# A change to a kernel

A Trainium2 kernel in raw Bass. Each change is traced through the code before it is run; then its result is given, and at the end why.

## The inputs

From the reference program:

~~~python
kernel_name = 'mk_flamingo_gated_d2_seqx_r4_9062c3'
~~~

The reference program's inputs, by name, type and shape:

~~~text
x: float32 [4, 512, 512]
ctx_1024: float32 [4, 512, 256]
g_xattn: float32 [2]
g_ffn: float32 [2]
L0_xattn_in_proj_w: float32 [512, 256]
L0_xattn_conv_w: float32 [512, 4]
L0_xattn_conv_b: float32 [512]
L0_xattn_x_proj_w: float32 [48, 512]
L0_xattn_dt_proj_w: float32 [512, 16]
L0_xattn_dt_proj_b: float32 [512]
L0_xattn_A_log: float32 [512, 16]
L0_xattn_D: float32 [512]
L0_ffn_gate_w: float32 [8, 512]
L0_ffn_w1: float32 [8, 512, 2048]
L0_ffn_b1: float32 [8, 2048]
L0_ffn_w2: float32 [8, 2048, 512]
L0_ffn_b2: float32 [8, 512]
L1_xattn_in_proj_w: float32 [512, 256]
L1_xattn_conv_w: float32 [512, 1, 4]
L1_xattn_conv_b: float32 [512]
L1_xattn_x_proj_w: float32 [48, 512]
L1_xattn_dt_proj_w: float32 [512, 16]
L1_xattn_dt_proj_b: float32 [512]
L1_xattn_A_log: float32 [512, 16]
L1_xattn_D: float32 [512]
L1_ffn_W1: float32 [2048, 512]
L1_ffn_W2: float32 [512, 2048]
L1_ffn_W3: float32 [2048, 512]
~~~

## The kernel

This version passes the check below. Parts that the changes do not touch are left out, as marked.

~~~python
from contextlib import ExitStack
import numpy as np
import concourse.bass as bass
from concourse import mybir
P = 128
NB, L, DM = 4, 512, 512
DC, DI, DS, DR, TAPS = 256, 512, 16, 16, 4
E, F = 8, 2048
ET = DI // P
TT = L // P
TILES = NB * TT
NC = 4
CH = DS // NC
KC = DC // P
KD = DM // P
FG = 512
FT = FG // P
NG = F // FG
HB = NB // 2
HTOK = HB * L
HTILES = HTOK // P
P_W, P_CB, P_DB, P_D, P_AL = 0, TAPS, TAPS + 1, TAPS + 2, TAPS + 3
NPAR = TAPS + 3 + DS
EPS = 1e-5
S_X, S_W, S_H = 256.0, 256.0, 64.0
N_SCALE = float(S_W / np.sqrt(F))
# ... lines 27 to 29 left out
ALU = mybir.AluOpType
ACT = mybir.ActivationFunctionType
AX = mybir.AxisListType
class Chain:
    def __init__(self, eng, sem):
        self.eng, self.sem, self.base, self.n, self.outer = eng, sem, 0, 0, []
    def step(self, ins):
        ins.then_inc(self.sem, 1)
        self.n += 1
    def join(self):
        self.eng.wait_ge(self.sem, self.base + self.n)
    def link(self, ins):
        self.step(ins)
        self.join()
    def enter(self, i, per):
        self.outer.append((self.base, self.n))
        self.base, self.n = self.base + self.n + i * per, 0
    def leave(self, per, count):
        assert self.n == per, f"the body marks {self.n}, not {per}"
        self.base, self.n = self.outer.pop()
        self.n += per * count
def build(nc, d):
    ctx = ExitStack()
    sb = lambda name, shape, dt=F32: ctx.enter_context(nc.sbuf_tensor(name, shape, dt))
    sem = lambda name: ctx.enter_context(nc.semaphore(name))
    bank = [ctx.enter_context(nc.psum_tensor(f"bank{i}", [P, 512], F32)) for i in range(8)]
# ... lines 56 to 63 left out
    par = [sb(f"par{l}", [P, ET, NPAR]) for l in range(2)]
# ... lines 65 to 84 left out
    onec = sb("onec", [P, 1])
# ... lines 86 to 93 left out
    l4, q4 = dA[:, 0], dA[:, 1]
    hd = pool[:, 10432:10432 + P]
    bcf = bc[:, :, :, :].rearrange("p a n t -> p (a n t)")
    wv = v(bcf, 0, 16 * DM, "p (h d) -> p h d", h=16)
    wz = v(bcf, 16 * DM, 16 * DM, "p (h d) -> p h d", h=16)
    zg = v(pt[:, :, :, :].rearrange("p s a t -> p (s a t)"), 0, TT * L, "p (t d) -> p t d", t=TT)
    stx = v(pool, 11264, 2 * CH * L, "p (s n t) -> p s n t", s=2, n=CH)
    stA = lambda c: st[:, c] if c < 2 else stx[:, c - 2]
    zt = v(pool, 1024, 2 * L, "p (s t) -> p s t", s=2)
    ctxb = v(pool, 0, KC * L, "p (k t) -> p k t", k=KC)
    u1 = v(pool, 5120, ET * L, "p (e t) -> p e t", e=ET)
    l1, q1, e1, r1 = (v(pool, o, 2 * L, "p (s t) -> p s t", s=2) for o in (2048, 3072, 7168, 8192))
    xTf = v(pool, 12288, 2 * KD * P, "p (s k t) -> p s k t", s=2, k=KD)
    logit = v(pool, 13312, TILES * E, "p (t e) -> p t e", t=TILES)
    lwork = v(pool, 13440, TILES * E, "p (t e) -> p t e", t=TILES)
    ones = pool[:, 13568:13568 + P]
    half = lambda o, n: pool[:, o:o + n // 2].bitcast(F16)
    xT = half(0, 2 * KD * HTOK).rearrange("p (a k t) -> p a k t", a=2, k=KD)
    w1g = half(4096, 2 * KD * FG).rearrange("p (a k f) -> p a k f", a=2, k=KD)
    w2g = half(6144, 2 * FT * DM).rearrange("p (a k f) -> p a k f", a=2, k=FT)
    hT = half(8192, 4 * FT * L).rearrange("p (a s f t) -> p a s f t", a=2, s=2, f=FT)
# ... lines 115 to 130 left out
    two = lambda name: [sem(f"{name}{l}") for l in range(2)]
    dma_w = two("dma_w")
    xin = two("xin")
    tap_last = two("tap_last")
    conv = two("conv")
    u_ready = two("u_ready")
    xdbl = two("xdbl")
    xd_ready = two("xd_ready")
    dtraw = two("dtraw")
    soft = two("soft")
    prep_ready = two("prep_ready")
    xd_out = two("xd_out")
    u_out = two("u_out")
    dd_out = two("dd_out")
    butterfly, had_mm, had_hi, had_lo = sem("butterfly"), sem("had_mm"), sem("had_hi"), sem("had_lo")
    had_out = two("had_out")
    slots = lambda name: [[sem(f"{name}{l}{s}") for s in range(2)] if l or name == "pt_in" else [] for l in range(2)]
    pt_in = slots("pt_in")
    bc_in = [sem(f"bc_in{c}") for c in range(NC)]
    dA_ready = slots("dA_ready")
    dA_free = slots("dA_free")
    bx_ready = slots("bx_ready")
    p_ready = slots("p_ready")
    st_free = slots("st_free")
    a_exp, a_bx, a_scan, a_p = sem("a_exp"), sem("a_bx"), sem("a_scan"), sem("a_p")
    a_summed = sem("a_summed")
# ... lines 157 to 160 left out
    y1_out = two("y1_out")
# ... lines 162 to 170 left out
    h_full, hid_hi, hid_lo = sem("h_full"), sem("hid_hi"), sem("hid_lo")
    up_done, down_done, evac_done = sem("up_done"), sem("down_done"), sem("evac_done")
    g_stats, g_std, g_norm, g_z = sem("g_stats"), sem("g_std"), sem("g_norm"), sem("g_z")
    y1_in, g_gated, g_turned, g_added = sem("y1_in"), sem("g_gated"), sem("g_turned"), sem("g_added")
    g_xturned, g_xhi, g_xT = sem("g_xturned"), sem("g_xhi"), sem("g_xT")
    cw_in, cw2_in = sem("cw_in"), sem("cw2_in")
    cw_hi, cw_lo = sem("cw_hi"), sem("cw_lo")
    c_up, c_sg, c_full, c_hi, c_lo, c_down, c_evac = (sem(x) for x in ("c_up", "c_sg", "c_full", "c_hi", "c_lo", "c_down", "c_evac"))
    out_sem = sem("out_sem")
    CR_BANK, CR_ONE, CR_TWO, CR_ST, CR_UP, CR_HID, CR_DOWN, CR_EV, CR_RING = ET, 1, 2, 3, 2 * FT, FT, 2 * TT, 3 * TT, NC
    opening = [(s, CR_BANK) for s in conv] + [(s, CR_RING) for s in (a_bx, a_p, a_summed)] + [(a_scan, CR_TWO), (soft[1], CR_TWO), (prep_ready[1], CR_TWO), (xin[1], CR_ONE),
               (y_gated, CR_TWO), (z_out, CR_ONE), (y_added, CR_TWO), (up_done, CR_UP), (h_full, CR_HID), (hid_lo, CR_TWO),
               (w1_lo, CR_ONE), (w2_lo, CR_ONE), (cw_lo, CR_ONE),
               (down_done, CR_DOWN), (evac_done, CR_EV), (b2_used, CR_ONE), (g_added, CR_BANK), (g_xT, CR_BANK),
               (c_up, CR_UP), (c_full, CR_TWO), (c_lo, CR_TWO), (c_down, CR_DOWN), (c_evac, CR_EV)]
    opening += [(s, CR_ONE) for g in (soft[:1], xd_out, u_out, dd_out, prep_ready[:1], y1_out, had_out) for s in g]
    opening += [(unit_done, CR_TWO)]
    opening += [(s, n) for g, n in ((dA_free, CR_ONE), (p_ready, CR_TWO), (st_free, CR_ST)) for l in g for s in l]
    block = ctx.enter_context(nc.Block())
    ENGINES = 5
    def end_phase(eng, k):
        eng.drain().then_inc(phase, 1)
        eng.wait_ge(phase, ENGINES * k)
    def hold(eng):
        eng.sem_inc(held, 1)
    flat = lambda ap: ap.rearrange("p n t -> p (n t)")
# ... lines 197 to 200 left out
    def _(sp):
# ... lines 202 to 204 left out
        def weights(l):
            sp.dma_start(inw, d[f"inw{l}"].rearrange("(k p) e -> p k e", p=P)).then_inc(dma_w[l], 16)
            sp.dma_start(xpw, d[f"xpw{l}"].rearrange("(k p) m -> p k m", p=P)).then_inc(dma_w[l], 16)
            sp.dma_start(dtw[32:48, :], d[f"dtw{l}"]).then_inc(dma_w[l], 16)
        weights(0)
        for l in range(2):
            sp.dma_start(par[l][:, :, :], d[f"par{l}"].rearrange("p (e n) -> p e n", e=ET)).then_inc(dma_par, 16)
        sp.dma_start(gates[:, :], d["gates"].to_broadcast([P, 4])).then_inc(dma_par, 16)
        sp.dma_start(iota[:, :], d["iota"].to_broadcast([P, E])).then_inc(dma_par, 16)
# ... lines 214 to 218 left out
        with sp.Fori(0, NB) as b:
            sp.wait_ge(z_ready, b + 1)
            sp.dma_start(d["z"][bass.ds(b, 1)].rearrange("o t p d -> p (o t) d"), zg).then_inc(z_out, 16)
            sp.wait_ge(xd_ready[0], b + 1)
            sp.dma_start(d["bc0"][bass.ds(b, 1)].rearrange("o n t -> (o n) t"), xd[0:32, :]).then_inc(xd_out[0], 16)
            sp.wait_ge(u_ready[0], ET * b + ET)
            sp.dma_start(d["prep0"][bass.ds(b, 1), 0].rearrange("o e p t -> p (o e) t"),
                         u4[:, bass.ds(b % 2, 1)].rearrange("p o e t -> p (o e) t")).then_inc(u_out[0], 16)
            sp.wait_ge(prep_ready[0], b + 1 + CR_ONE)
            sp.dma_start(d["prep0"][bass.ds(b, 1), 1].rearrange("o e p t -> p (o e) t"), l4).then_inc(dd_out[0], 16)
            sp.dma_start(d["prep0"][bass.ds(b, 1), 2].rearrange("o e p t -> p (o e) t"), q4).then_inc(dd_out[0], 16)
        sp.wait_ge(dtraw[0], ET * NB)
        weights(1)
        for h in range(4):
            sp.wait_ge(had_lo, 4 * h + 4)
            for a in range(2):
                sp.dma_start(d["w2h"][a, 4 * h * P:4 * h * P + 4 * P].rearrange("(h p) d -> p h d", p=P), w2s[:, h % 2, :, a]).then_inc(had_out[h % 2], 16)
        sp.wait_ge(xd_out[0], 16 * NB + CR_ONE)
        sp.wait_ge(u_out[0], 16 * NB + CR_ONE)
        sp.wait_ge(dd_out[0], 32 * NB + CR_ONE)
        sp.wait_ge(z_out, 16 * NB + CR_ONE)
        for s in range(2):
            sp.wait_ge(had_out[s], 32 * 2 + CR_ONE)
        sp.wait_ge(dma_x, 16)
        end_phase(sp, 1)
        def load(b, et):
            sp.wait_ge(y_gated, ET * b + et - 2 + 1 + CR_TWO)
            sp.dma_start(pt[:, et % 2], d["prep0"][bass.ds(b, 1), :, et].rearrange("o a p t -> p (o a) t")).then_inc(pt_in[0][et % 2], 16)
            sp.dma_start(zt[:, et % 2, :], d["z"][bass.ds(b, 1), et].rearrange("o p t -> p (o t)")).then_inc(pt_in[0][et % 2], 16)
        def spread(b, a, c, done):
            src = d["bc0"][bass.ds(b, 1), DS * a + CH * c:DS * a + CH * c + CH, :].rearrange("o n t -> o (n t)")
            sp.dma_start(flat(bc[:, a, CH * c:CH * c + CH, :]), src.to_broadcast([P, CH * L])).then_inc(done[c], 16)
        with sp.Fori(0, NB) as b:
            load(b, 0)
            sp.wait_ge(xin[1], ET * b + CR_ONE)
            sp.dma_start(ctxb, d["ctxT"].rearrange("(k p) t -> p k t", p=P)[:, :, bass.ds(b * L, L)]).then_inc(ctx_in, 16)
            for c in range(NC):
                n = NC * ET * (b - 1) + NC * (ET - 1) + c + 1
                sp.wait_ge(a_bx, n + CR_RING)
                spread(b, 0, c, a_b_in)
                sp.wait_ge(a_p, n + CR_RING)
                spread(b, 1, c, a_c_in)
            load(b, 1)
            load(b, 2)
            sp.wait_ge(u_ready[1], ET * b + ET)
            sp.dma_start(d["prep1"][bass.ds(b, 1), 0].rearrange("o e p t -> p (o e) t"), u1).then_inc(u_out[1], 16)
            sp.wait_ge(xd_ready[1], b + 1)
            sp.dma_start(d["bc1"][bass.ds(b, 1)].rearrange("o n t -> (o n) t"), xd[0:32, :]).then_inc(xd_out[1], 16)
            load(b, 3)
        sp.wait_ge(xd_out[1], 16 * NB + CR_ONE)
        sp.wait_ge(u_out[1], 16 * NB + CR_ONE)
        sp.wait_ge(dd_out[1], 64 * NB + CR_ONE)
        end_phase(sp, 2)
        def unit_load(b, et):
            sp.wait_ge(st_free[1][1], 8 * b + 2 * (et - 2) + 2 + CR_ST)
            sp.dma_start(pt[:, et % 2], d["prep1"][bass.ds(b, 1), :, et].rearrange("o a p t -> p (o a) t")).then_inc(pt_in[1][et % 2], 16)
        def bc_load(b, c):
            sp.wait_ge(p_ready[1][c % 2], 8 * (b - 1) + 2 * (ET - 1) + c // 2 + 1 + CR_TWO)
            for a in range(2):
                src = d["bc1"][bass.ds(b, 1), DS * a + CH * c:DS * a + CH * c + CH, :].rearrange("o n t -> o (n t)")
                sp.dma_start(flat(bc[:, a, CH * c:CH * c + CH, :]), src.to_broadcast([P, CH * L])).then_inc(bc_in[c], 16)
        for hf in range(2):
            sp.wait_ge(xT_ready, HTILES * hf + HTILES)
# ... lines 282 to 288 left out
        with sp.Fori(0, 2) as hf:
            sp.wait_ge(up_done, 64 * hf + CR_UP)
            for a in range(2):
                sp.dma_start(xT[:, a], d["xT"][bass.ds(hf, 1), a].rearrange("o (k p) t -> p (o k) t", p=P)).then_inc(xT_in, 16)
            with sp.Fori(0, 2) as i:
                e = sp.value_load(d["sel"][0:1, bass.ds(i, 1)], min_val=0, max_val=E - 1)
                j = 2 * hf + i
                sp.wait_ge(hid_lo, 32 * j + CR_TWO)
                sp.dma_start(b1s[:, :], d["b1"][bass.ds(e, 1)].rearrange("o p f -> p (o f)")).then_inc(b1_in, 16)
                sp.dma_start(b2b, d["b2"][bass.ds(e, 1)].to_broadcast([P, DM])).then_inc(b2_in, 16)
                for k in range(NG):
# ... lines 300 to 308 left out
                    if k == 0:
                        bc_load(j, 2)
                        bc_load(j, 3)
                    sp.wait_ge(st_free[1][1], 2 * w + CR_ST)
                    sp.dma_start(one(d["y1"][bass.ds(w, 1)].rearrange("o p t -> p o t")), yt[:, (k - 1) % 2, :]).then_inc(y1_out[(k - 1) % 2], 16)
        sp.wait_ge(st_free[1][1], 2 * NB * ET + CR_ST)
        sp.dma_start(d["y1"][NB * ET], yt[:, 1, :]).then_inc(y1_out[1], 16)
        sp.wait_ge(y1_out[0], 16 * 8 + CR_ONE)
        sp.wait_ge(y1_out[1], 16 * 9 + CR_ONE)
        end_phase(sp, 4)
        with sp.Fori(0, NB) as b:
            sp.wait_ge(g_added, ET * b + CR_BANK)
            sp.dma_start(y1b, d["y1"][bass.ds(ET * b + 1, ET)].rearrange("e p t -> p e t")).then_inc(y1_in, 16)
        end_phase(sp, 5)
        with sp.Fori(0, 2) as hf:
            for g in range(NG):
# ... lines 325 to 327 left out
                sp.dma_start(stage3, d["W3T"][:, g * FG:g * FG + FG].rearrange("(k p) f -> p k f", p=P)).then_inc(cw_in, 16)
                sp.wait_ge(c_down, 8 * w + CR_DOWN)
                for a in range(2):
                    sp.dma_start(w2g[:, a], d["w2h"][a, g * FG:g * FG + FG].rearrange("(k p) f -> p k f", p=P)).then_inc(cw2_in, 16)
# ... lines 332 to 335 left out
    def _(pe):
        mm = nc.tensor.matmul
        pe.wait_ge(dma_ctx, 16)
        def in_proj(b):
            for et in range(ET):
                pe.wait_ge(conv[0], ET * b + et + 1)
                for k in range(KC):
                    last = mm(bank[et][:, :], inw[:, k, et * P:et * P + P], ctxT[:, k, bass.ds(b * L, L)],
                              start=(k == 0), stop=(k == KC - 1))
                last.then_inc(xin[0], 1)
        def x_proj(b):
            pe.wait_ge(soft[0], b + CR_ONE)
            for k in range(ET):
                pe.wait_ge(u_ready[0], ET * b + k + 1)
                last = mm(bank[4][0:48, :], xpw[:, k, :], u_of(b, k), start=(k == 0), stop=(k == ET - 1))
            last.then_inc(xdbl[0], 1)
        def dt_proj(b):
            pe.wait_ge(xd_ready[0], b + 1)
            for et in range(ET):
                mm(bank[4 + et][:, :], dtw[32:48, et * P:et * P + P], xd[32:48, :], start=True, stop=True).then_inc(dtraw[0], 1)
# ... lines 356 to 364 left out
        pe.wait_ge(butterfly, 1)
        pe.wait_ge(conv[0], ET * NB + CR_BANK)
        for h in range(16):
            if h >= 4:
# ... lines 369 to 371 left out
        def turn(bk, src, done):
            for k in range(4):
                last = nc.tensor.transpose(bk[:, k * P:k * P + P], src[:, k * P:k * P + P], ident[:, :])
            last.then_inc(done, 1)
        def reduce_chunk(b, et, c):
            pe.wait_ge(a_p, NC * (ET * b + et) + c + 1 + CR_RING)
            for n in range(CH):
                last = mm(bank[et % 2][:, :], ident[:, :], stA(c)[:, n, :], start=(c == 0 and n == 0), stop=(c == NC - 1 and n == CH - 1))
            last.then_inc(a_summed, 1)
        def turn_unit(b, et):
            pe.wait_ge(y_gated, ET * b + et + 1 + CR_TWO)
            pe.wait_ge(y_added, ET * b + et - 2 + 1 + CR_TWO)
            turn(bank[2 + et % 2], yt[:, et % 2, :], y_turned)
        def in_proj1(b):
            pe.wait_ge(ctx_in, 16 * b + 16)
            for et in range(ET):
                pe.wait_ge(soft[1], 2 * (b - 1) + et // 2 + 1 + CR_TWO)
                for k in range(KC):
                    last = mm(bank[4 + et][:, :], inw[:, k, et * P:et * P + P], ctxb[:, k, :], start=(k == 0), stop=(k == KC - 1))
                last.then_inc(xin[1], 1)
        def x_proj1(b):
            pe.wait_ge(conv[1], ET * b + 1 + CR_BANK)
            for k in range(ET):
                pe.wait_ge(u_ready[1], ET * b + k + 1)
                last = mm(bank[4][0:48, :], xpw[:, k, :], u1[:, k, :], start=(k == 0), stop=(k == ET - 1))
            last.then_inc(xdbl[1], 1)
        def dt_proj1(b):
            pe.wait_ge(xd_ready[1], b + 1)
            for et in range(ET):
                mm(bank[4 + et][:, :], dtw[32:48, et * P:et * P + P], xd[32:48, :], start=True, stop=True).then_inc(dtraw[1], 1)
        def scan_sums(b, first):
            for et in range(ET):
                pe.wait_ge(unit_done, ET * b + et - 2 + 1 + CR_TWO)
                if et == 0:
                    in_proj1(b)
                reduce_chunk(b, et, 0)
                if et == 1:
                    x_proj1(b)
                reduce_chunk(b, et, 1)
                if et == 1:
                    dt_proj1(b)
                if et:
                    turn_unit(b, et - 1)
                elif not first:
                    turn_unit(b - 1, ET - 1)
                reduce_chunk(b, et, 2)
                reduce_chunk(b, et, 3)
        pe.wait_ge(dma_w[1], 48)
        scan_sums(0, True)
        with pe.Fori(0, NB - 1) as b:
            scan_sums(b + 1, False)
        turn_unit(NB - 1, ET - 1)
        end_phase(pe, 2)
        for t in range(TILES):
            pe.wait_ge(ln_done, 4 + t // TT + 1)
            if t >= 2:
# ... lines 428 to 437 left out
        def mm3(out, wt, tok, first, last_k):
            for m, (a, b) in enumerate(((0, 0), (0, 1), (1, 0))):
                ins = mm(out, wt[a], tok[b], start=(first and m == 0), stop=(last_k and m == 2))
            return ins
        with pe.Fori(0, 2) as hf:
            pe.wait_ge(xT_in, 32 * hf + 32)
            hold(pe)
            with pe.Fori(0, 2) as i:
                for k in range(NG):
                    w = 4 * (2 * hf + i) + k
                    pe.wait_ge(w1_lo, w + 1 + CR_ONE)
                    for g in range(2):
                        for f in range(FT):
                            pe.wait_ge(h_full, 8 * w + 4 * g + f - 4 + 1 + CR_HID)
                            for kd in range(KD):
                                last = mm3(bank[f][:, :], [w1g[:, a, kd, f * P:f * P + P] for a in range(2)],
# ... lines 454 to 456 left out
                    for g in range(2):
                        pe.wait_ge(hid_lo, 8 * w + 4 * g + FT + CR_TWO)
                        for t in range(TT):
                            pe.wait_ge(evac_done, 8 * w + 4 * g + t - 4 + 1 + CR_EV)
                            for f in range(FT):
                                last = mm3(bank[4 + t][:, :], [hT[:, a, g, f, t * P:t * P + P] for a in range(2)],
# ... lines 463 to 465 left out
        with pe.Fori(0, NB) as b:
            pe.wait_ge(g_gated, b + 1)
            for et in range(ET):
                pe.wait_ge(g_added, ET * b + et - 4 + 1 + CR_BANK)
                turn(bank[et], st[:, 1, et, :], g_turned)
            pe.wait_ge(g_norm, 2 * b + 2)
            for t in range(TT):
                pe.wait_ge(g_xT, TT * b + t - 4 + 1 + CR_BANK)
                turn(bank[4 + t], st[:, 0, t, :], g_xturned)
        end_phase(pe, 5)
        with pe.Fori(0, 2) as hf:
            for gi in range(NG):
                w = NG * hf + gi
                pe.wait_ge(cw_lo, w + 1 + CR_ONE)
                for g in range(2):
                    for f in range(FT):
                        pe.wait_ge(c_full, 8 * w + 4 * g + f - 2 + 1 + CR_TWO)
                        for m, wt in enumerate((w1g, w3g)):
                            for kd in range(KD):
# ... lines 485 to 489 left out
                for g in range(2):
                    pe.wait_ge(c_lo, 8 * w + 4 * g + FT + CR_TWO)
                    for t in range(TT):
                        pe.wait_ge(c_evac, 8 * w + 4 * g + t - 4 + 1 + CR_EV)
                        for f in range(FT):
                            last = mm3(bank[4 + t][:, :], [hT[:, a, g, f, t * P:t * P + P] for a in range(2)],
# ... lines 496 to 498 left out
    def _(act):
        A = nc.scalar.activation
        own = Chain(act, act_own)
# ... lines 502 to 507 left out
        def std(stats, done, n):
            act.wait_ge(stats, n)
            A(rstd[:, :], mv[:, :, 1], ACT.Sqrt, bias=epsc[:, 0:1]).then_inc(done, 1)
        def last_taps(b):
            for et in range(ET):
                act.wait_ge(xin[0], ET * b + et + 1)
                A(u_of(b, et), bank[et][:, :], ACT.Identity, bias=par[0][:, et, P_CB:P_CB + 1],
                  scale=par[0][:, et, P_W + TAPS - 1:P_W + TAPS]).then_inc(tap_last[0], 1)
        def silu_u(b):
            for et in range(ET):
                act.wait_ge(conv[0], ET * b + et + 1 + CR_BANK)
                hold(act)
                A(u_of(b, et), u_of(b, et), ACT.Silu).then_inc(u_ready[0], 1)
        def silu_z(b):
            act.wait_ge(ln_done, b + 1)
            A(flat(zg), flat(zg), ACT.Silu).then_inc(z_ready, 1)
        def copy_xd(b):
            act.wait_ge(xdbl[0], b + 1)
            act.wait_ge(xd_out[0], 16 * b + CR_ONE)
            A(xd[0:48, :], bank[4][0:48, :], ACT.Copy).then_inc(xd_ready[0], 1)
        def softplus(b):
            act.wait_ge(prep_ready[0], b + CR_ONE)
            for et in range(ET):
                act.wait_ge(dtraw[0], ET * b + et + 1)
                A(r4[:, et, :], bank[4 + et][:, :], ACT.Relu, bias=par[0][:, et, P_DB:P_DB + 1])
                ab = A(e4[:, et, :], bank[4 + et][:, :], ACT.Abs, bias=par[0][:, et, P_DB:P_DB + 1])
            own.link(ab)
            own.link(A(e4, e4, ACT.Exp, scale=-1.0))
            act.wait_ge(dd_out[0], 32 * b + CR_ONE)
            A(l4, e4, ACT.Ln, bias=onec[:, 0:1]).then_inc(soft[0], 1)
        last_taps(0)
        silu_u(0)
        with act.Fori(0, NB - 1) as b:
            own.enter(b, 2)
            copy_xd(b)
            std(ln_stats, ln_std, b + 1)
            act.wait_ge(u_out[0], 16 * b + CR_ONE)
            act.wait_ge(prep_ready[0], b + CR_ONE)
            last_taps(b + 1)
            softplus(b)
# ... lines 548 to 554 left out
        for h in range(16):
            act.wait_ge(had_mm, h + 1)
            if h >= 8 and h % 4 == 0:
                act.wait_ge(had_out[h // 4 % 2], 32 + CR_ONE)
            A(w2s[:, h // 4 % 2, h % 4, 0], bank[h % 4][:, :], ACT.Copy, scale=N_SCALE).then_inc(had_hi, 1)
        end_phase(act, 1)
        def exp_chunk(slot, delta, l, et, c):
            for n in range(CH):
                last = A(dA[:, slot, n, 1:], delta, ACT.Exp, scale=negA[l][:, et, CH * c + n:CH * c + n + 1])
            return last
        def exps0(b, et, c):
            if c == 0:
                act.wait_ge(pt_in[0][et % 2], 32 * (2 * b + et // 2) + 32)
            act.wait_ge(a_scan, NC * (ET * b + et) + c - 2 + 1 + CR_TWO)
            exp_chunk(c % 2, pt[:, et % 2, 1, 1:], 0, et, c).then_inc(a_exp, 1)
        def exps(b, et, c):
            s, m = c % 2, 8 * b + 2 * et + c // 2
            if c == 0:
                act.wait_ge(pt_in[1][et % 2], 16 * (2 * b + et // 2) + 16)
            act.wait_ge(dA_free[1][s], m + CR_ONE)
            exp_chunk(s, pt[:, et % 2, 1, 1:], 1, et, c).then_inc(dA_ready[1][s], 1)
        def last_taps1(b):
            act.wait_ge(u_out[1], 16 * b + CR_ONE)
            act.wait_ge(prep_ready[1], 2 * b + CR_TWO)
            for et in range(ET):
                act.wait_ge(xin[1], ET * b + et + 1 + CR_ONE)
                A(u1[:, et, :], bank[4 + et][:, :], ACT.Identity, bias=par[1][:, et, P_CB:P_CB + 1],
                  scale=par[1][:, et, P_W + TAPS - 1:P_W + TAPS]).then_inc(tap_last[1], 1)
        def silu1(b):
            for et in range(ET):
                act.wait_ge(conv[1], ET * b + et + 1 + CR_BANK)
                A(u1[:, et, :], u1[:, et, :], ACT.Silu).then_inc(u_ready[1], 1)
        def soft1(b, h):
            act.wait_ge(prep_ready[1], 2 * b + h + CR_TWO)
            act.wait_ge(dd_out[1], 64 * b + 32 * h + CR_ONE)
            for s in range(2):
                et = 2 * h + s
                act.wait_ge(dtraw[1], ET * b + et + 1)
                A(r1[:, s, :], bank[4 + et][:, :], ACT.Relu, bias=par[1][:, et, P_DB:P_DB + 1])
                ab = A(e1[:, s, :], bank[4 + et][:, :], ACT.Abs, bias=par[1][:, et, P_DB:P_DB + 1])
            own.link(ab)
            own.link(A(flat(e1), flat(e1), ACT.Exp, scale=-1.0))
            A(flat(l1), flat(e1), ACT.Ln, bias=onec[:, 0:1]).then_inc(soft[1], 1)
        def store1(b, h):
            act.wait_ge(prep_ready[1], 2 * b + h + 1 + CR_TWO)
            for a, part in enumerate((l1, q1)):
                act.dma_start(d["prep1"][bass.ds(b, 1), 1 + a, 2 * h:2 * h + 2].rearrange("o e p t -> p (o e) t"), part).then_inc(dd_out[1], 16)
        act.wait_ge(dA_zero, 1)
        with act.Fori(0, NB) as b:
            own.enter(b, 4)
            for et in range(ET):
                exps0(b, et, 0)
                if et == 3:
                    soft1(b, 1)
                exps0(b, et, 1)
                if et == 0:
                    last_taps1(b)
                if et == 1:
                    act.wait_ge(xdbl[1], b + 1)
                    act.wait_ge(xd_out[1], 16 * b + CR_ONE)
                    A(xd[0:48, :], bank[4][0:48, :], ACT.Copy).then_inc(xd_ready[1], 1)
                exps0(b, et, 2)
                if et == 2:
                    store1(b, 0)
                exps0(b, et, 3)
                if et == 0:
                    silu1(b)
                if et == 1:
                    soft1(b, 0)
                if et == 3:
                    store1(b, 1)
            own.leave(4, NB)
        end_phase(act, 2)
        for g in range(NB):
            std(ln_stats, ln_std, NB + g + 1)
            for t in range(TT * g, TT * g + TT):
                if t == HTILES:
                    act.wait_ge(xT_out, 32)
                act.wait_ge(xn_turned, t + 1)
                o = (t % HTILES) * P
# ... lines 635 to 639 left out
        act.wait_ge(rt_in, 1)
        A(lexp[:, :, :], lsel[:, :, :], ACT.Exp).then_inc(rt_exp, 1)
        end_phase(act, 3)
        def gelu(w, k, g, f):
            n = 8 * w + 4 * g + f
            act.wait_ge(up_done, n + 1 + CR_UP)
            act.wait_ge(hid_lo, n - 2 + 1 + CR_TWO)
            A(h32[:, f % 2], bank[f][:, :], ACT.Gelu_apprx_tanh, bias=b1s[:, k * FT + f:k * FT + f + 1], scale=1 / (S_X * S_W)).then_inc(h_full, 1)
            if f == 0:
                act.wait_ge(down_done, 8 * w + 4 * g + 4 - 8 + CR_DOWN)
            act.wait_ge(h_full, n + 1 + CR_HID)
            A(hT[:, 0, g, f, :], h32[:, f % 2], ACT.Copy, scale=S_H).then_inc(hid_hi, 1)
        def split_hi(arrived, n, dst, src, used, n_used, done):
            act.wait_ge(arrived, n)
            act.wait_ge(used, n_used)
            A(dst.rearrange("p k f -> p (k f)"), src.rearrange("p k f -> p (k f)"), ACT.Copy, scale=S_W).then_inc(done, 1)
        with act.Fori(0, 2) as hf:
            with act.Fori(0, 2) as i:
# ... lines 658 to 675 left out
        with act.Fori(0, NB) as b:
            std(g_stats, g_std, 2 * b + 1)
            act.wait_ge(g_norm, 2 * b + 1)
            A(flat(st[:, 1]), flat(st[:, 1]), ACT.Silu).then_inc(g_z, 1)
            std(g_stats, g_std, 2 * b + 2)
            for t in range(TT):
# ... lines 682 to 684 left out
        with act.Fori(0, 2) as hf:
            for gi in range(NG):
                w = NG * hf + gi
                act.wait_ge(cw_in, 32 * w + 32)
                act.wait_ge(c_up, 8 * w + CR_UP)
                A(w1g[:, 0].rearrange("p k f -> p (k f)"), stage.rearrange("p k f -> p (k f)"), ACT.Copy, scale=S_W)
                A(w3g[:, 0].rearrange("p k f -> p (k f)"), stage3.rearrange("p k f -> p (k f)"), ACT.Copy, scale=S_W).then_inc(cw_hi, 1)
                def hi(n, g, f):
                    act.wait_ge(c_full, n + 1 + CR_TWO)
                    A(hT[:, 0, g, f, :], h32[:, f % 2], ACT.Copy).then_inc(c_hi, 1)
                for g in range(2):
                    for f in range(FT):
                        n = 8 * w + 4 * g + f
                        act.wait_ge(c_up, n + 1 + CR_UP)
                        act.wait_ge(c_full, n - 2 + 1 + CR_TWO)
                        A(sg[:, f % 2, :], bank[f % 2][:, :], ACT.Silu, scale=1 / (S_X * S_W)).then_inc(c_sg, 1)
                        if f == 0:
                            act.wait_ge(c_down, 8 * w + 4 * g + 4 - 8 + CR_DOWN)
                        hi(n, g, f)
    @block.vector
    def _(dve):
        V = nc.vector
        own = Chain(dve, dve_own)
# ... lines 708 to 710 left out
        dve.wait_ge(dma_par, 16 * 6)
        def norm(tile_ap, dst, stats, std_done, done, n, scale=1.0):
            for t in range(TT):
                ins = V.bn_stats(bnst[:, t, :], tile_ap(t))
# ... lines 715 to 725 left out
            ins.then_inc(done, 1)
        def taps(u, l, first, done):
            for tap in range(1, TAPS):
                for et in range(ET):
                    if tap == 1:
                        dve.wait_ge(tap_last[l], first + et + 1)
                    o = u(et, tap)
                    ins = V.scalar_tensor_tensor(out=o, in0=bank[4 * l + et][:, 0:L - tap], scalar=par[l][:, et, P_W + TAPS - 1 - tap:P_W + TAPS - tap],
                                                 in1=o, op0=ALU.mult, op1=ALU.add)
                    if tap == TAPS - 1:
                        ins.then_inc(done, 1)
                if tap < TAPS - 1:
                    own.link(ins)
        def convolve(b):
            taps(lambda et, tap: u4[:, bass.ds(b % 2, 1), et, tap:].rearrange("p o t -> p (o t)"), 0, ET * b, conv[0])
        def delta(ef, rf, lf, qf, u, done):
            own.link(V.tensor_scalar(qf, ef, 1.0, 1.0, ALU.add, ALU.subtract))
            own.link(V.tensor_tensor(qf, ef, qf, ALU.subtract))
            own.link(V.tensor_tensor(lf, lf, qf, ALU.add))
            own.link(V.tensor_tensor(lf, lf, rf, ALU.add))
            V.tensor_tensor(qf, lf, u, ALU.mult).then_inc(done, 1)
        def delta0(b):
            dve.wait_ge(soft[0], b + 1 + CR_ONE)
            delta(flat(e4), flat(r4), flat(l4), flat(q4), u4[:, bass.ds(b % 2, 1)].rearrange("p o e t -> p (o e t)"), prep_ready[0])
        def delta1(b, h):
            dve.wait_ge(soft[1], 2 * b + h + 1 + CR_TWO)
            delta(*(flat(x) for x in (e1, r1, l1, q1)), flat(u1[:, 2 * h:2 * h + 2, :]), prep_ready[1])
        def norm_z(b):
            dve.wait_ge(z_out, 16 * b + CR_ONE)
            hold(dve)
            norm(lambda t: tile_of(TT * b + t), lambda t: zg[:, t, :], ln_stats, ln_std, ln_done, b + 1)
        convolve(0)
        dve.wait_ge(dma_x, 16)
        with dve.Fori(0, NB - 1) as b:
            own.enter(b, 8)
            norm_z(b)
# ... lines 762 to 766 left out
        for h in range(16):
            dve.wait_ge(had_hi, h + 1)
            V.scalar_tensor_tensor(out=w2s[:, h // 4 % 2, h % 4, 1], in0=bank[h % 4][:, :], scalar=N_SCALE, in1=w2s[:, h // 4 % 2, h % 4, 0],
                                   op0=ALU.mult, op1=ALU.subtract).then_inc(had_lo, 1)
        end_phase(dve, 1)
        def scan0(b, et, c):
            n = NC * (ET * b + et) + c
            dve.wait_ge(a_exp, n + 1)
            dve.wait_ge(a_bx, n + 1 + CR_RING)
            V.tensor_tensor_scan(flat(stA(c)), flat(dA[:, c % 2]), flat(stA(c)), 0.0, ALU.mult, ALU.add).then_inc(a_scan, 1)
            if et == 0:
                dve.wait_ge(a_c_in[c], 16 * b + 16)
            dve.wait_ge(a_scan, n + 1 + CR_TWO)
            V.tensor_tensor(stA(c), stA(c), bc[:, 1, CH * c:CH * c + CH, :], ALU.mult).then_inc(a_p, 1)
        def scan(b, et, c):
            s, m = c % 2, 8 * b + 2 * et + c // 2
            dve.wait_ge(dA_ready[1][s], m + 1)
            dve.wait_ge(bx_ready[1][s], m + 1)
            V.tensor_tensor_scan(flat(st[:, s]), flat(dA[:, s]), flat(st[:, s]), 0.0, ALU.mult, ALU.add).then_inc(dA_free[1][s], 1)
        def times_c(b, et, c):
            s, m = c % 2, 8 * b + 2 * et + c // 2
            dve.wait_ge(dA_free[1][s], m + 1 + CR_ONE)
            V.tensor_tensor(st[:, s], st[:, s], bc[:, 1, CH * c:CH * c + CH, :], ALU.mult).then_inc(p_ready[1][s], 1)
        dve.wait_ge(gates_ready, 1)
        def gate_unit(b, et):
            s, u = et % 2, ET * b + et
            dve.wait_ge(a_summed, NC * u + NC + CR_RING)
            V.scalar_tensor_tensor(out=yt[:, s, :], in0=pt[:, s, 0, :], scalar=par[0][:, et, P_D:P_D + 1], in1=bank[s][:, :],
                                   op0=ALU.mult, op1=ALU.add).then_inc(unit_done, 1)
            dve.wait_ge(unit_done, u + 1 + CR_TWO)
            V.tensor_tensor(yt[:, s, :], yt[:, s, :], zt[:, s, :], ALU.mult).then_inc(y_gated, 1)
        def add_unit(b, et):
            dve.wait_ge(y_turned, ET * b + et + 1)
            xs = x_sb[:, bass.ds(TT * b, TT), et * P:et * P + P]
            V.scalar_tensor_tensor(out=xs, in0=bank[2 + et % 2][:, :].rearrange("p (t e) -> p t e", t=TT), scalar=gates[:, 0:1],
                                   in1=xs, op0=ALU.mult, op1=ALU.add).then_inc(y_added, 1)
        def scan_batch(b, first):
            for et in range(ET):
                before = (b, et - 1) if et else (b - 1, ET - 1)
                scan0(b, et, 0)
                if et or not first:
                    gate_unit(*before)
                scan0(b, et, 1)
                if et or not first:
                    add_unit(*before)
                if et == 0:
                    taps(lambda et, tap: u1[:, et, tap:], 1, ET * b, conv[1])
                if et == 2:
                    delta1(b, 0)
                scan0(b, et, 2)
                if et == 3:
                    delta1(b, 1)
                scan0(b, et, 3)
        own.enter(0, 2 + 2 * 4)
        scan_batch(0, True)
        own.leave(2 + 2 * 4, 1)
        with dve.Fori(0, NB - 1) as b:
            own.enter(b, 2 + 2 * 4)
            scan_batch(b + 1, False)
            own.leave(2 + 2 * 4, NB - 1)
        gate_unit(NB - 1, ET - 1)
# ... lines 828 to 830 left out
        for g in range(NB):
# ... lines 832 to 834 left out
            for t in range(TT * g, TT * g + TT):
# ... lines 836 to 838 left out
                V.tensor_tensor(xT[:, 1, :, o:o + P], bank[4 + t % 2][:, :].rearrange("p (k t) -> p k t", k=KD), xT[:, 0, :, o:o + P],
                                ALU.subtract).then_inc(xT_ready, 1)
        dve.wait_ge(logit_mm, TILES)
        own.link(V.tensor_scalar(logit[:, :, :], bank[6][:, 0:TILES * E].rearrange("p (t e) -> p t e", e=E), 1 / S_X, None, ALU.mult))
        V.tensor_reduce(out=lsum[:, :], in_=logit[:, :, :].rearrange("p t e -> p e t"), axis=AX.X, op=ALU.add).then_inc(lsum_in, 1)
        dve.wait_ge(lsum_mm, 1)
        own.link(V.tensor_copy(lsum[:, :], bank[7][:, 0:E]))
# ... lines 846 to 870 left out
        def b_times(b, et, c):
            s, m = c % 2, 8 * b + 2 * et + c // 2
            if c == 0:
                dve.wait_ge(pt_in[1][et % 2], 16 * (2 * b + et // 2) + 16)
            if et == 0:
                dve.wait_ge(bc_in[c], 32 * b + 32)
            dve.wait_ge(st_free[1][s], m + CR_ST)
            V.tensor_tensor(st[:, s], pt[:, et % 2, 2:3, :].to_broadcast([P, CH, L]), bc[:, 0, CH * c:CH * c + CH, :],
                            ALU.mult).then_inc(bx_ready[1][s], 1)
# ... lines 880 to 882 left out
                def cf(t, src=coef):
                    return src[:, bass.ds(hf, 1), bass.ds(i, 1), t].rearrange("p a b -> p (a b)")
                def lo_hidden(w, g, f):
                    dve.wait_ge(hid_hi, 8 * w + 4 * g + f + 1)
                    V.scalar_tensor_tensor(out=hT[:, 1, g, f, :], in0=h32[:, f % 2], scalar=S_H, in1=hT[:, 0, g, f, :],
                                           op0=ALU.mult, op1=ALU.subtract).then_inc(hid_lo, 1)
                def lo_weights(hi, n, dst, done):
                    dve.wait_ge(hi, n)
                    f2 = lambda ap: ap.rearrange("p k f -> p (k f)")
                    V.scalar_tensor_tensor(out=f2(dst[:, 1]), in0=f2(stage), scalar=S_W, in1=f2(dst[:, 0]),
                                           op0=ALU.mult, op1=ALU.subtract).then_inc(done, 1)
                def evac(w, t):
                    dve.wait_ge(down_done, 8 * w + t + 1 + CR_DOWN)
                    dve.wait_ge(evac_done, 8 * w + t + 1 - 8 + CR_EV)
                    xt = tile_of(HTILES * hf + t)
                    V.scalar_tensor_tensor(out=xt, in0=bank[4 + t % 4][:, :], scalar=cf(t), in1=xt, op0=ALU.mult, op1=ALU.add).then_inc(evac_done, 1)
# ... lines 899 to 988 left out
    def _(gp):
        G = nc.gpsimd
        own = Chain(gp, pool_own)
# ... lines 992 to 1036 left out
def kernel(**a):
# ... lines 1038 to 1068 left out
    d = {k: nc.dram_tensor(f"in_{k}", v.shape, mybir.dt.from_np(v.dtype), kind="ExternalInput").ap() for k, v in host.items()}
    scratch = {"bc0": [NB, 2 * DS, L], "bc1": [NB, 2 * DS, L], "prep0": [NB, 3, ET, P, L], "prep1": [NB, 3, ET, P, L],
               "z": [NB, TT, P, L], "y1": [1 + NB * ET, P, L], "xT": [2, 2, DM, HTOK], "w2h": [2, F, DM]}
    for k, shape in scratch.items():
        d[k] = nc.dram_tensor(k, shape, F16 if k in ("xT", "w2h") else F32, kind="Internal").ap()
    d["sel"] = nc.dram_tensor("sel", [1, 8], U32, kind="Internal").ap()
    d["out"] = nc.dram_tensor("out_0", [NB * L, DM], F32, kind="ExternalOutput").ap()
# ... lines 1076 to 1079 left out
~~~

## The check

Each version is built for the chip and then run in the instruction-level simulator with its race detector on. The run must end, and the outputs must be finite and agree with the reference within bounds. A version can fail by a data race, a semaphore race, a deadlock, NaN or inf, wrong values, a read of memory that it has not written, or a refusal by the build. The simulator fills memory that was never written with NaN and refuses most reads of bytes that still belong to an earlier tile.

## Change 1, to the kernel above

~~~diff
--- before.py
+++ after.py
@@ -102,7 +102,8 @@
     zt = v(pool, 1024, 2 * L, "p (s t) -> p s t", s=2)
     ctxb = v(pool, 0, KC * L, "p (k t) -> p k t", k=KC)
     u1 = v(pool, 5120, ET * L, "p (e t) -> p e t", e=ET)
-    l1, q1, e1, r1 = (v(pool, o, 2 * L, "p (s t) -> p s t", s=2) for o in (2048, 3072, 7168, 8192))
+    l1, e1 = (v(pool, o, 4 * L, "p (h s t) -> p h s t", h=2, s=2) for o in (2048, 7168))
+    r1 = v(pool, 0, 2 * L, "p (s t) -> p s t", s=2)
     xTf = v(pool, 12288, 2 * KD * P, "p (s k t) -> p s k t", s=2, k=KD)
     logit = v(pool, 13312, TILES * E, "p (t e) -> p t e", t=TILES)
     lwork = v(pool, 13440, TILES * E, "p (t e) -> p t e", t=TILES)
@@ -141,7 +142,8 @@
     prep_ready = two("prep_ready")
     xd_out = two("xd_out")
     u_out = two("u_out")
-    dd_out = two("dd_out")
+    dd_out = sem("dd_out")
+    dd1_out = two("dd1_out")
     butterfly, had_mm, had_hi, had_lo = sem("butterfly"), sem("had_mm"), sem("had_hi"), sem("had_lo")
     had_out = two("had_out")
     slots = lambda name: [[sem(f"{name}{l}{s}") for s in range(2)] if l or name == "pt_in" else [] for l in range(2)]
@@ -178,12 +180,12 @@
     c_up, c_sg, c_full, c_hi, c_lo, c_down, c_evac = (sem(x) for x in ("c_up", "c_sg", "c_full", "c_hi", "c_lo", "c_down", "c_evac"))
     out_sem = sem("out_sem")
     CR_BANK, CR_ONE, CR_TWO, CR_ST, CR_UP, CR_HID, CR_DOWN, CR_EV, CR_RING = ET, 1, 2, 3, 2 * FT, FT, 2 * TT, 3 * TT, NC
-    opening = [(s, CR_BANK) for s in conv] + [(s, CR_RING) for s in (a_bx, a_p, a_summed)] + [(a_scan, CR_TWO), (soft[1], CR_TWO), (prep_ready[1], CR_TWO), (xin[1], CR_ONE),
+    opening = [(s, CR_BANK) for s in conv] + [(s, CR_RING) for s in (a_bx, a_p, a_summed)] + [(a_scan, CR_TWO), (soft[1], CR_TWO), (prep_ready[1], CR_TWO),
                (y_gated, CR_TWO), (z_out, CR_ONE), (y_added, CR_TWO), (up_done, CR_UP), (h_full, CR_HID), (hid_lo, CR_TWO),
                (w1_lo, CR_ONE), (w2_lo, CR_ONE), (cw_lo, CR_ONE),
                (down_done, CR_DOWN), (evac_done, CR_EV), (b2_used, CR_ONE), (g_added, CR_BANK), (g_xT, CR_BANK),
                (c_up, CR_UP), (c_full, CR_TWO), (c_lo, CR_TWO), (c_down, CR_DOWN), (c_evac, CR_EV)]
-    opening += [(s, CR_ONE) for g in (soft[:1], xd_out, u_out, dd_out, prep_ready[:1], y1_out, had_out) for s in g]
+    opening += [(s, CR_ONE) for g in (soft[:1], xd_out, u_out, [dd_out], dd1_out, prep_ready[:1], y1_out, had_out) for s in g]
     opening += [(unit_done, CR_TWO)]
     opening += [(s, n) for g, n in ((dA_free, CR_ONE), (p_ready, CR_TWO), (st_free, CR_ST)) for l in g for s in l]
     block = ctx.enter_context(nc.Block())
@@ -225,8 +227,8 @@
             sp.dma_start(d["prep0"][bass.ds(b, 1), 0].rearrange("o e p t -> p (o e) t"),
                          u4[:, bass.ds(b % 2, 1)].rearrange("p o e t -> p (o e) t")).then_inc(u_out[0], 16)
             sp.wait_ge(prep_ready[0], b + 1 + CR_ONE)
-            sp.dma_start(d["prep0"][bass.ds(b, 1), 1].rearrange("o e p t -> p (o e) t"), l4).then_inc(dd_out[0], 16)
-            sp.dma_start(d["prep0"][bass.ds(b, 1), 2].rearrange("o e p t -> p (o e) t"), q4).then_inc(dd_out[0], 16)
+            sp.dma_start(d["prep0"][bass.ds(b, 1), 1].rearrange("o e p t -> p (o e) t"), l4).then_inc(dd_out, 16)
+            sp.dma_start(d["prep0"][bass.ds(b, 1), 2].rearrange("o e p t -> p (o e) t"), q4).then_inc(dd_out, 16)
         sp.wait_ge(dtraw[0], ET * NB)
         weights(1)
         for h in range(4):
@@ -235,7 +237,7 @@
                 sp.dma_start(d["w2h"][a, 4 * h * P:4 * h * P + 4 * P].rearrange("(h p) d -> p h d", p=P), w2s[:, h % 2, :, a]).then_inc(had_out[h % 2], 16)
         sp.wait_ge(xd_out[0], 16 * NB + CR_ONE)
         sp.wait_ge(u_out[0], 16 * NB + CR_ONE)
-        sp.wait_ge(dd_out[0], 32 * NB + CR_ONE)
+        sp.wait_ge(dd_out, 32 * NB + CR_ONE)
         sp.wait_ge(z_out, 16 * NB + CR_ONE)
         for s in range(2):
             sp.wait_ge(had_out[s], 32 * 2 + CR_ONE)
@@ -250,7 +252,7 @@
             sp.dma_start(flat(bc[:, a, CH * c:CH * c + CH, :]), src.to_broadcast([P, CH * L])).then_inc(done[c], 16)
         with sp.Fori(0, NB) as b:
             load(b, 0)
-            sp.wait_ge(xin[1], ET * b + CR_ONE)
+            sp.wait_ge(prep_ready[1], 2 * b + CR_TWO)
             sp.dma_start(ctxb, d["ctxT"].rearrange("(k p) t -> p k t", p=P)[:, :, bass.ds(b * L, L)]).then_inc(ctx_in, 16)
             for c in range(NC):
                 n = NC * ET * (b - 1) + NC * (ET - 1) + c + 1
@@ -267,7 +269,8 @@
             load(b, 3)
         sp.wait_ge(xd_out[1], 16 * NB + CR_ONE)
         sp.wait_ge(u_out[1], 16 * NB + CR_ONE)
-        sp.wait_ge(dd_out[1], 64 * NB + CR_ONE)
+        for h in range(2):
+            sp.wait_ge(dd1_out[h], 32 * NB + CR_ONE)
         end_phase(sp, 2)
         def unit_load(b, et):
             sp.wait_ge(st_free[1][1], 8 * b + 2 * (et - 2) + 2 + CR_ST)
@@ -408,13 +411,13 @@
                 if et == 1:
                     x_proj1(b)
                 reduce_chunk(b, et, 1)
-                if et == 1:
-                    dt_proj1(b)
                 if et:
                     turn_unit(b, et - 1)
                 elif not first:
                     turn_unit(b - 1, ET - 1)
                 reduce_chunk(b, et, 2)
+                if et == 1:
+                    dt_proj1(b)
                 reduce_chunk(b, et, 3)
         pe.wait_ge(dma_w[1], 48)
         scan_sums(0, True)
@@ -533,7 +536,7 @@
                 ab = A(e4[:, et, :], bank[4 + et][:, :], ACT.Abs, bias=par[0][:, et, P_DB:P_DB + 1])
             own.link(ab)
             own.link(A(e4, e4, ACT.Exp, scale=-1.0))
-            act.wait_ge(dd_out[0], 32 * b + CR_ONE)
+            act.wait_ge(dd_out, 32 * b + CR_ONE)
             A(l4, e4, ACT.Ln, bias=onec[:, 0:1]).then_inc(soft[0], 1)
         last_taps(0)
         silu_u(0)
@@ -577,7 +580,7 @@
             act.wait_ge(u_out[1], 16 * b + CR_ONE)
             act.wait_ge(prep_ready[1], 2 * b + CR_TWO)
             for et in range(ET):
-                act.wait_ge(xin[1], ET * b + et + 1 + CR_ONE)
+                act.wait_ge(xin[1], ET * b + et + 1)
                 A(u1[:, et, :], bank[4 + et][:, :], ACT.Identity, bias=par[1][:, et, P_CB:P_CB + 1],
                   scale=par[1][:, et, P_W + TAPS - 1:P_W + TAPS]).then_inc(tap_last[1], 1)
         def silu1(b):
@@ -586,26 +589,26 @@
                 A(u1[:, et, :], u1[:, et, :], ACT.Silu).then_inc(u_ready[1], 1)
         def soft1(b, h):
             act.wait_ge(prep_ready[1], 2 * b + h + CR_TWO)
-            act.wait_ge(dd_out[1], 64 * b + 32 * h + CR_ONE)
+            act.wait_ge(dd1_out[h], 32 * b + CR_ONE)
             for s in range(2):
                 et = 2 * h + s
                 act.wait_ge(dtraw[1], ET * b + et + 1)
                 A(r1[:, s, :], bank[4 + et][:, :], ACT.Relu, bias=par[1][:, et, P_DB:P_DB + 1])
-                ab = A(e1[:, s, :], bank[4 + et][:, :], ACT.Abs, bias=par[1][:, et, P_DB:P_DB + 1])
+                ab = A(e1[:, h, s, :], bank[4 + et][:, :], ACT.Abs, bias=par[1][:, et, P_DB:P_DB + 1])
             own.link(ab)
-            own.link(A(flat(e1), flat(e1), ACT.Exp, scale=-1.0))
-            A(flat(l1), flat(e1), ACT.Ln, bias=onec[:, 0:1]).then_inc(soft[1], 1)
+            own.link(A(flat(e1[:, h]), flat(e1[:, h]), ACT.Exp, scale=-1.0))
+            A(flat(l1[:, h]), flat(e1[:, h]), ACT.Ln, bias=onec[:, 0:1]).then_inc(soft[1], 1)
         def store1(b, h):
             act.wait_ge(prep_ready[1], 2 * b + h + 1 + CR_TWO)
-            for a, part in enumerate((l1, q1)):
-                act.dma_start(d["prep1"][bass.ds(b, 1), 1 + a, 2 * h:2 * h + 2].rearrange("o e p t -> p (o e) t"), part).then_inc(dd_out[1], 16)
+            for a, part in enumerate((l1[:, h], e1[:, h])):
+                act.dma_start(d["prep1"][bass.ds(b, 1), 1 + a, 2 * h:2 * h + 2].rearrange("o e p t -> p (o e) t"), part).then_inc(dd1_out[h], 16)
         act.wait_ge(dA_zero, 1)
         with act.Fori(0, NB) as b:
             own.enter(b, 4)
             for et in range(ET):
                 exps0(b, et, 0)
-                if et == 3:
-                    soft1(b, 1)
+                if et >= 2:
+                    soft1(b, et - 2)
                 exps0(b, et, 1)
                 if et == 0:
                     last_taps1(b)
@@ -614,15 +617,11 @@
                     act.wait_ge(xd_out[1], 16 * b + CR_ONE)
                     A(xd[0:48, :], bank[4][0:48, :], ACT.Copy).then_inc(xd_ready[1], 1)
                 exps0(b, et, 2)
-                if et == 2:
-                    store1(b, 0)
                 exps0(b, et, 3)
                 if et == 0:
                     silu1(b)
-                if et == 1:
-                    soft1(b, 0)
-                if et == 3:
-                    store1(b, 1)
+                if et >= 2:
+                    store1(b, et - 2)
             own.leave(4, NB)
         end_phase(act, 2)
         for g in range(NB):
@@ -739,9 +738,9 @@
         def convolve(b):
             taps(lambda et, tap: u4[:, bass.ds(b % 2, 1), et, tap:].rearrange("p o t -> p (o t)"), 0, ET * b, conv[0])
         def delta(ef, rf, lf, qf, u, done):
-            own.link(V.tensor_scalar(qf, ef, 1.0, 1.0, ALU.add, ALU.subtract))
-            own.link(V.tensor_tensor(qf, ef, qf, ALU.subtract))
-            own.link(V.tensor_tensor(lf, lf, qf, ALU.add))
+            own.link(V.tensor_tensor(lf, lf, rf, ALU.add))
+            own.link(V.tensor_scalar(rf, ef, 1.0, 1.0, ALU.add, ALU.subtract))
+            own.link(V.tensor_tensor(rf, ef, rf, ALU.subtract))
             own.link(V.tensor_tensor(lf, lf, rf, ALU.add))
             V.tensor_tensor(qf, lf, u, ALU.mult).then_inc(done, 1)
         def delta0(b):
@@ -749,7 +748,7 @@
             delta(flat(e4), flat(r4), flat(l4), flat(q4), u4[:, bass.ds(b % 2, 1)].rearrange("p o e t -> p (o e t)"), prep_ready[0])
         def delta1(b, h):
             dve.wait_ge(soft[1], 2 * b + h + 1 + CR_TWO)
-            delta(*(flat(x) for x in (e1, r1, l1, q1)), flat(u1[:, 2 * h:2 * h + 2, :]), prep_ready[1])
+            delta(*(flat(x) for x in (e1[:, h], r1, l1[:, h], e1[:, h])), flat(u1[:, 2 * h:2 * h + 2, :]), prep_ready[1])
         def norm_z(b):
             dve.wait_ge(z_out, 16 * b + CR_ONE)
             hold(dve)
@@ -804,18 +803,16 @@
             for et in range(ET):
                 before = (b, et - 1) if et else (b - 1, ET - 1)
                 scan0(b, et, 0)
+                scan0(b, et, 1)
                 if et or not first:
                     gate_unit(*before)
-                scan0(b, et, 1)
+                if et == 0:
+                    taps(lambda et, tap: u1[:, et, tap:], 1, ET * b, conv[1])
+                scan0(b, et, 2)
                 if et or not first:
                     add_unit(*before)
-                if et == 0:
-                    taps(lambda et, tap: u1[:, et, tap:], 1, ET * b, conv[1])
-                if et == 2:
-                    delta1(b, 0)
-                scan0(b, et, 2)
-                if et == 3:
-                    delta1(b, 1)
+                if et >= 2:
+                    delta1(b, et - 2)
                 scan0(b, et, 3)
         own.enter(0, 2 + 2 * 4)
         scan_batch(0, True)
~~~

### Trace

1. Diff hunks in order.
 - Layout: `l1` and `e1` become `[P,2,2,L]` at pool columns 2048 and 7168; `r1` moves to column 0; `q1` goes away.
 - Semaphores: `dd_out` becomes one semaphore, with two new ones `dd1_out[h]`; `opening` loses `(xin[1], CR_ONE)` and gains `[dd_out], dd1_out`.
 - SP: phase 1 stores mark `dd_out`; the `ctxb` load waits for `prep_ready[1]` instead of `xin[1]`; the phase 2 end waits for both `dd1_out`.
 - PE: `dt_proj1` moves from after chunk 1 to after chunk 2 at et 1.
 - ACT: `xin[1]` threshold drops by one; `soft1` and `store1` index by h; `soft1(b,0)` moves from et 1 to et 2, and both stores move to the end of et 2 and et 3.
 - DVE: `delta` uses `rf` as scratch; `delta1` passes `e1[:, h]` as both `ef` and `qf`; `scan_batch` runs chunk 1 before `gate_unit`, and chunk 2 before `add_unit`.

2. Space and shapes. `l1` covers 2048..4096, exactly the old l1 plus q1. `e1` covers 7168..9216, the old e1 plus r1. `u1` is 5120..7168 and `zt` 1024..2048, so neither is touched. `r1` covers 0..1024, the same columns as `ctxb` (KC*L = 1024). `l1[:, h]` is `[P,2,512]`, so `flat` accepts it and it matches `u1[:, 2*h:2*h+2, :]` at 1024 elements. The store destination `p (o e) t` is `[P,2,512]` too. Only the r1/ctxb alias is a new overlap.

3. Can `r1` overwrite `ctxb` while PE reads it? `soft1(b,0)` writes r1 at et 2, and ACT has already waited in `last_taps1` for `xin[1] >= ET*b+et+1`, up to 4b+4. With the opening gone, those values count exactly four matmul groups per batch: b=0 gives 1..4, b=1 gives 5..8, b=3 gives 13..16. The increment sits on the last matmul of each group, and TensorE matmuls complete in program order, as the Trainium skill's TensorE page states. Every read of `ctxb` is therefore over.

4. Can the next `ctxb` load overwrite a live `r1`? SP waits `prep_ready[1] >= 2*b + CR_TWO`. At b=0 the opening 2 meets it; at b=1 the value 4 needs both `delta1(0,·)`; at b=3 it needs 8, six deltas. The increment is on the last multiply, which no longer reads rf, but each earlier step is `own.link`, which joins before the next issues. The last read of rf has completed. The PE reads of the older ctxb are also before it, through xin, ACT, soft and DVE. The removed xin wait is covered.

5. `r1` shared between the halves: `soft1(b,1)` waits `prep_ready[1] >= 2*b+1+2`, which is the opening plus 2b deltas plus `delta1(b,0)`. The Relu of half 1 cannot meet a DVE read of half 0.

6. `e1[:, h]` now holds q until the DMA has read it. Writers: Abs and Exp on ACT, then the final multiply on DVE after waiting for `soft[1] >= 2b+h+3`, whose increment is on the Ln that reads e1. The final multiply reads `lf, u`, not ef, and the earlier reads of ef are joined. `store1(b,h)` waits `prep_ready[1] >= 2b+h+3`, the increment of that multiply. The next batch's Abs waits `dd1_out[h] >= 32*b+1`: two DMAs of 16 per batch and half, so 33 at b=1 requires both. No further increment to `dd1_out[h]` can be issued before that wait, so partial completions cannot be mixed. SP ends with 129, which is 1 + 4*32. `part` order l1, e1 goes to prep1 slots 1 and 2, as delta and q should.

7. Arithmetic of `delta`: l+r, then r=(e+1)-1, r=e-r, l+=r, q=l*u. This is relu + ln(1+e) + (e-((e+1)-1)), the same sum. With relu 0 the rounding is the same; with relu positive the tiny correction may round away at about one ulp. In layer 0, does overwriting `r4` matter? Its next writer, Relu in `softplus(b+1)`, waits for `prep_ready[0]`, and soft[0] orders the earlier Relu before DVE. Four links remain, so per-batch counts are taps 2 + delta 8 = 10 on DVE and 4 on ACT, matching `enter`.

8. PSUM banks 4..7. `dt_proj1` still follows `xd_ready[1]`, after ACT's copy of bank 4; `x_proj1` waited for four `u_ready[1]`, each after conv of its bank, so tap reads of banks 4..7 are over. `soft1(b,0)` now reads banks 4,5 at et 2 and `soft1(b,1)` banks 6,7 at et 3. `in_proj1(b+1)` waits `soft[1] >= 2b+et//2+1+2`: 2b+3 for banks 4,5 and 2b+4 for 6,7, so no bank meets two engines. Moving `dt_proj1` past `turn_unit` leaves banks 2,3 independent.

9. Deadlock at et 1: PE runs chunk 0, `x_proj1`, chunk 1, turn of unit 0, chunk 2, `dt_proj1`, chunk 3. `x_proj1` needs silu at the end of ACT et 0, which needs DVE taps at et 0, which need `last_taps1` after exps0(0,1). DVE reaches taps after scans 0,1 and the previous unit's gate, whose four chunk sums PE made before this batch. Turn of unit 0 needs y_gated, now after scan(1,1); PE's chunk 1 needs only that scan. Chunk 2 needs scan(1,2), needing exps0(1,2), after ACT's xd copy, which needs xdbl from before. No cycle there.

10. At et 2: ACT does exps0(2,0), soft1(b,0) (dtraw from et 1), exps0 1..3, then store1(b,0). DVE does scans 0,1, gate, scan 2, add, delta1(b,0), scan 3. Store waits for that delta, whose only ACT needs precede the store. At et 3, soft1(b,1) needs delta1(b,0), already earlier. `add_unit` after scan 2 needs only a turn that PE does before chunk 2.

11. SP against these moves: load(b,2) needs unit 0 gated (DVE et 1), load(b,3) unit 1 (DVE et 2), load(b+1,0) unit 2 (et 3), and load(b+1,1) unit 3, gated at the next et 0 after scans 0,1 that use only load(b+1,0) and spreads issued before load(b+1,1). The spreads wait for chunks of (b,3), all scanned. The ctxb wait needs delta1(b,1), in et 3. At b=1 this chain is met, so no cycle appears.

12. `gate_unit` later: yt slot u%2 was last read by turn of u-2, and DVE passed `add_unit(u-2)`, which waited for that turn. Bank u%2 is rewritten by PE for u+2 only after `unit_done` of u. `pt` and `zt` are reloaded after `y_gated`. These stay ordered.

13. The Pool engine's body and the code applying `opening` are left out; nothing is concluded about them, and the removed `q1` and changed `dd_out` appear in no unseen line that can be judged.

14. Weighing: no printed line leads to a fault. The riskiest new access is r1 over ctxb; `sp.wait_ge(prep_ready[1], 2 * b + CR_TWO)` closes one side and ACT's xin wait closes the other. The version is expected to pass.

Verdict before the run: it passes the check (chance of passing: 88 in 100).

### Result

The version passed the check.

## Why change 1 passed

A near version failed with a semaphore race:

~~~text
SemaphoreRace: Activation (I-4315) waits for semaphore $136 dd_out1 >= 96, which can be met by Activation (I-4359) (incremented it to 80), Activation (I-4364) (incremented it to 96) and also by Activation (I-4421) (incremented it to 112), Activation (I-4426) (incremented it to 128): on hardware the wait may pass after either.
~~~

From that version to this one (the hunks that bear on the fault; 4 others are left out):

~~~diff
--- before.py
+++ after.py
@@ -143,5 +143,6 @@
     xd_out = two("xd_out")
     u_out = two("u_out")
-    dd_out = two("dd_out")
+    dd_out = sem("dd_out")
+    dd1_out = two("dd1_out")
     butterfly, had_mm, had_hi, had_lo = sem("butterfly"), sem("had_mm"), sem("had_hi"), sem("had_lo")
     had_out = two("had_out")
@@ -179,11 +180,11 @@
     c_up, c_sg, c_full, c_hi, c_lo, c_down, c_evac = (sem(x) for x in ("c_up", "c_sg", "c_full", "c_hi", "c_lo", "c_down", "c_evac"))
     out_sem = sem("out_sem")
-    CR_BANK, CR_ONE, CR_TWO, CR_ST, CR_UP, CR_HID, CR_DOWN, CR_EV, CR_RING, CR_DD = ET, 1, 2, 3, 2 * FT, FT, 2 * TT, 3 * TT, NC, 64
-    opening = [(s, CR_BANK) for s in conv] + [(s, CR_RING) for s in (a_bx, a_p, a_summed)] + [(a_scan, CR_TWO), (soft[1], CR_TWO), (prep_ready[1], CR_TWO), (dd_out[1], CR_DD),
+    CR_BANK, CR_ONE, CR_TWO, CR_ST, CR_UP, CR_HID, CR_DOWN, CR_EV, CR_RING = ET, 1, 2, 3, 2 * FT, FT, 2 * TT, 3 * TT, NC
+    opening = [(s, CR_BANK) for s in conv] + [(s, CR_RING) for s in (a_bx, a_p, a_summed)] + [(a_scan, CR_TWO), (soft[1], CR_TWO), (prep_ready[1], CR_TWO),
                (y_gated, CR_TWO), (z_out, CR_ONE), (y_added, CR_TWO), (up_done, CR_UP), (h_full, CR_HID), (hid_lo, CR_TWO),
                (w1_lo, CR_ONE), (w2_lo, CR_ONE), (cw_lo, CR_ONE),
                (down_done, CR_DOWN), (evac_done, CR_EV), (b2_used, CR_ONE), (g_added, CR_BANK), (g_xT, CR_BANK),
                (c_up, CR_UP), (c_full, CR_TWO), (c_lo, CR_TWO), (c_down, CR_DOWN), (c_evac, CR_EV)]
-    opening += [(s, CR_ONE) for g in (soft[:1], xd_out, u_out, dd_out[:1], prep_ready[:1], y1_out, had_out) for s in g]
+    opening += [(s, CR_ONE) for g in (soft[:1], xd_out, u_out, [dd_out], dd1_out, prep_ready[:1], y1_out, had_out) for s in g]
     opening += [(unit_done, CR_TWO)]
     opening += [(s, n) for g, n in ((dA_free, CR_ONE), (p_ready, CR_TWO), (st_free, CR_ST)) for l in g for s in l]
@@ -588,5 +590,5 @@
         def soft1(b, h):
             act.wait_ge(prep_ready[1], 2 * b + h + CR_TWO)
-            act.wait_ge(dd_out[1], 64 * (b - 1) + 32 * h + 32 + CR_DD)
+            act.wait_ge(dd1_out[h], 32 * b + CR_ONE)
             for s in range(2):
                 et = 2 * h + s
@@ -600,5 +602,5 @@
             act.wait_ge(prep_ready[1], 2 * b + h + 1 + CR_TWO)
             for a, part in enumerate((l1[:, h], e1[:, h])):
-                act.dma_start(d["prep1"][bass.ds(b, 1), 1 + a, 2 * h:2 * h + 2].rearrange("o e p t -> p (o e) t"), part).then_inc(dd_out[1], 16)
+                act.dma_start(d["prep1"][bass.ds(b, 1), 1 + a, 2 * h:2 * h + 2].rearrange("o e p t -> p (o e) t"), part).then_inc(dd1_out[h], 16)
         act.wait_ge(dA_zero, 1)
         with act.Fori(0, NB) as b:
~~~

The easiest place to break was reuse of `l1[:, h]` and `e1[:, h]` while their stores run. `soft1(b,1)` no longer waits for half 0's stores, so at `soft1(1,0)` four DMAs of batch 0 can be in flight.

`act.wait_ge(dd1_out[h], 32 * b + CR_ONE)` keeps this right. For b=1 it asks for 33, the opening 1 plus two increments of 16. Only `store1(0,h)` can supply them, because `store1(1,h)` comes later on ACT and waits for the delta that follows this `soft1`.

The near version counted both halves on `dd_out[1]`, with opening 64 and threshold `64 * (b - 1) + 32 * h + 32 + CR_DD`. At b=1, h=0 that is 96. The message lists I-4359 and I-4364 (80 and 96), likely `store1(0,0)`, and I-4421 and I-4426 (112 and 128), likely `store1(0,1)`. Later increments could meet the wait before half 0 had left.

The message states the rule. The Trainium skill's DMA page agrees: completion is not FIFO per issuing engine, and it advises one semaphore per in-flight slot.

The earlier passing kernel also shared `dd_out[1]`. Its threshold `64 * b + 32 * h + CR_ONE` (65 at b=1, h=0) required every DMA issued so far.

On a chip. No chip run of this version is shown, and a pass in the simulator leaves that open.

The trace in hindsight. Step 6 decided it: it recounts 33 and the final 129, and notes that no further increment to `dd1_out[h]` can be issued before the wait, so partial completions cannot mix. The near run failed at the spot where two halves shared one count.

Step 2 is false in "Only the r1/ctxb alias is a new overlap": `delta1` passes `e1[:, h]` as both `ef` and `qf`, so q newly shares e1's bytes. Step 6 later covers that sharing. Step 1 is false in "both stores move": `store1(b,1)` already stood at the end of et 3, and only `store1(b,0)` moved, from after chunk 2 to the end of et 2. The recounted thresholds in steps 3, 4, 5, 8 and 11 hold.

The pass settles, for the simulator, the r1/ctxb alias, the moved instructions and the reordered rounding. It also covers the Pool body and opening code that step 13 left open.

To carry over. When a buffer is split into halves whose DMA stores can be in flight together, check that every increment a wait does not count is ordered after that wait or after the increments it counts: for example by one semaphore per half, or by a threshold that requires every DMA issued so far.
